# A change to a kernel

A Trainium2 kernel in raw Bass. Each change is traced through the code before it is run; then its result is given, and at the end why.

## The kernel

This version passes the check below. Parts that the changes do not touch are left out, as marked.

~~~python
from contextlib import ExitStack
import concourse.bass as bass
from concourse import mybir
ALU = mybir.AluOpType
ACT = mybir.ActivationFunctionType
AX_X = mybir.AxisListType.X
F32 = mybir.dt.float32
F32R = mybir.dt.float32r
BF16 = mybir.dt.bfloat16
I32 = mybir.dt.int32
U32 = mybir.dt.uint32
P = 128
LN_EPS = 1e-5
LO = 64
OH_TILES = 16
GROUP = 7
RINGS = 5
TILE = 256
U_SLOT = 10
ROUTE_SLOT = 15
PLACE_SLOT = 18
GNN_LOADS = 15
SIGNALS = """
    dst_in small_in gnn_in zeroed numbers consts prep_done spare_sent bias_moved rows_zeroed
    beta_bc_ready beta_w1 w1_in b1_in b1_ready b2_in mix_ps mix_copied mix_ready wrg_ready
    w2_high w2_low onehot onehot_used degree sqrt_in sqrt_out feats_ready feat_kept
    pool_step dve_step
    hid_ps hid_ready gnn_ps x1_ready stats_ready var_ready std_ready norm_ready
    u_ready ut_ps ut_ready logit_ps logits_read mask_ready pos_ps dest_ready fill_ready table_ready
    pads_sent wcur_high wcur_ready
    xt_ps xth_ready xt_ready meta_step meta_ready tanh_ready weight_ready h_ps h_ready hth_ready htl_ready
    y_ps yb_ready y_ready y_sent carried
""".split()
def later(s, d):
    return not isinstance(s, int) or s >= d
def gnn_ffn_kernel(nc, x, dst, node_vec, g_wdeg, g_bdeg, g_wbet, g_bbet, g_wclo, g_bclo, g_weig, g_beig,
                   g_w1, g_b1, g_w2, g_b2, gamma, beta, wr, br, w1, b1, w2, b2, out):
    N, D = x.shape
    E, _, H = w1.shape
    n_edges = dst.shape[0]
    KD, KH = D // P, H // P
    EW = KD * H
    TILES = -(-N // P)
    TAIL = N - (TILES - 1) * P
    GROUPS = TILES // GROUP
    assert GROUPS * GROUP == TILES and RINGS < GROUPS <= RINGS + 2 and D == 256 and H == 512 and E == 8
    assert KH * D == EW
    NPAD = TILES * P
    HI = NPAD // LO
    EP = 125
    ECOLS = n_edges // EP
    CHUNKS = ECOLS // OH_TILES
    assert EP * ECOLS == n_edges and CHUNKS * OH_TILES == ECOLS and CHUNKS % 2 == 0
    REGION = NPAD + TILE
    ROW = D + 3
    SLOT_TILES = (2 * N + E * (TILE - 1)) // TILE
    SPARE_AT = E * REGION
    assert SLOT_TILES % 4 == 0
    with ExitStack() as ctx:
        def sb(name, shape, dt):
            return ctx.enter_context(nc.sbuf_tensor(name, shape, dt))
        def sem(name):
            return ctx.enter_context(nc.semaphore(name))
        ctx.enter_context(nc.allow_low_precision(reason="sums of row numbers are exact integers in float32"))
        ctx.enter_context(nc.allow_non_contiguous_dma(reason="a few short vectors are laid over partitions"))
        feat_dram = nc.dram_tensor("feat_dram", (5, NPAD), F32).ap()
        routed = nc.dram_tensor("routed", (SPARE_AT + TILE, ROW), F32).ap()
        w1r = sb("w1r", [P, E * EW], F32)
        w2h = sb("w2h", [P, E * EW], F32R)
        w2l = sb("w2l", [P, E * EW], F32R)
        b1t = sb("b1t", [P, E * KH], F32)
        b1_raw = sb("b1_raw", [P, E * KH], F32)
# ... lines 73 to 93 left out
        hbuf = sb("hbuf", [P, 2, KH, TILE], F32)
        hth = sb("hth", [P, 2, KH, TILE], F32R)
        htl = sb("htl", [P, 2, KH, TILE], F32R)
        w1cur = sb("w1cur", [P, 2, 2, EW], F32R)
# ... lines 98 to 103 left out
        gb = sb("gb", [P, 2, KD], F32)
# ... lines 105 to 128 left out
        ARENA = 13184
        arena = sb("arena", [P, ARENA], F32)
        def view(at, words):
            assert at + words <= ARENA
            return arena[:, at:at + words]
        RW = GROUP * ROW
        ring = [view(r * RW, RW).rearrange("p (j r) -> p j r", r=ROW) for r in range(RINGS)]
        at_feat = RINGS * RW
# ... lines 137 to 142 left out
        u_t = view(at_ut, 2 * D).rearrange("p (b k n) -> p b k n", b=2, k=KD)
# ... lines 144 to 156 left out
        used = [RW]
        def hist(words):
            used[0] += words
            assert used[0] <= RINGS * RW
            return view(used[0] - words, words)
        oh_hi = hist(2 * HI * OH_TILES // 2).bitcast(BF16).rearrange("p (b j t) -> p b j t", b=2, t=OH_TILES)
        oh_lo = hist(2 * LO * OH_TILES // 2).bitcast(BF16).rearrange("p (b j t) -> p b j t", b=2, t=OH_TILES)
        num_hi = hist(HI * OH_TILES // 2).bitcast(BF16).rearrange("p (j t) -> p j t", t=OH_TILES)
        num_lo = hist(LO * OH_TILES // 2).bitcast(BF16).rearrange("p (j t) -> p j t", t=OH_TILES)
        dst_hi = hist(ECOLS // 2).bitcast(BF16)
        dst_lo = hist(ECOLS // 2).bitcast(BF16)
        dst_i = hist(ECOLS).bitcast(I32)
        hi_i = hist(ECOLS).bitcast(I32)
        lo_i = hist(ECOLS).bitcast(I32)
        at_b2 = 3 * RW
        at_cmp = at_gt
        assert at_b2 + E * D <= RINGS * RW
# ... lines 174 to 178 left out
        bank = [ctx.enter_context(nc.psum_tensor(f"bank{i}", [P, 512], F32)) for i in range(8)]
        S = {}
# ... lines 181 to 190 left out
        def node_parts(dram, first, count):
            whole = count if first + count < TILES else count - 1
            parts = [(P, slice(0, whole), dram[first * P:(first + whole) * P, :].rearrange("(j p) d -> p j d", p=P))]
            if whole < count:
                parts.append((TAIL, whole, dram[(first + whole) * P:N, :]))
            return parts
        FIRST_PART = 4
        def store_of(t):
            g, j = divmod(t, GROUP)
            return (0, 16 * g + 16) if j < FIRST_PART else (1, 16 * g + (16 if g + 1 < GROUPS else 32))
        def u_tiles(slot):
            found = []
            for g in range(GROUPS):
                n = slot - GROUP * g - U_SLOT
                if 0 <= n < (GROUP + 1) // 2:
                    found += [GROUP * g + j for j in (2 * n, 2 * n + 1) if j < GROUP]
            return found
        LAST_SLOT = GROUP * (GROUPS - 1) + PLACE_SLOT
        @block.sync
        def _(sp):
            sp.dma_start(dst_i[0:EP, :], dst.rearrange("(p c) -> p c", c=ECOLS)).then_inc(S["dst_in"], 16)
            sp.dma_start(gb[:, 0, :], gamma.rearrange("(k p) -> p k", p=P)).then_inc(S["small_in"], 16)
            sp.dma_start(gb[:, 1, :], beta.rearrange("(k p) -> p k", p=P)).then_inc(S["small_in"], 16)
            for b in range(2):
                sp.dma_start(stage[b].rearrange("p (k d) -> p k d", k=KH), w2_dram[b]).then_inc(stage_w2[b], 16)
            sp.dma_start(wr_raw, wr.rearrange("(k p) e -> p k e", p=P)).then_inc(S["gnn_in"], 16)
            sp.dma_start(w1g, g_w1.rearrange("(k p) h -> p k h", p=P)).then_inc(S["gnn_in"], 16)
# ... lines 218 to 233 left out
            def load_x(g):
                for rows, j, part in node_parts(x, GROUP * g, GROUP):
                    sp.dma_start(ring[g % RINGS][0:rows, j, 0:D], part).then_inc(x_in[g % RINGS], 16)
            def load_features(g):
                sp.dma_start(feat[0:5, g % 2, :], feat_dram[:, g * GROUP * P:(g + 1) * GROUP * P]).then_inc(feat_in[g % 2], 16)
            load_x(0)
            with sp.Fori(1, E // 2) as i:
                for b in range(2):
                    sp.wait_ge(S["w2_low"], 2 * i + b - 1)
                    sp.dma_start(stage[b].rearrange("p (k d) -> p k d", k=KH),
                                 w2_dram[bass.ds(2 * i + b, 1)].rearrange("a p k d -> p (a k) d")).then_inc(stage_w2[b], 16)
            for k in range(KD):
                sp.dma_start(w1r[:, :].rearrange("p (e k h) -> p e k h", e=E, k=KD)[:, :, k, :],
                             w1[:, k * P:(k + 1) * P, :].rearrange("e p h -> p e h")).then_inc(S["w1_in"], 16)
            sp.wait_ge(S["feats_ready"], 1)
            sp.dma_start(feat_dram.rearrange("f (h l) -> h f l", l=LO), fw[:, 0:5, :]).then_inc(S["feat_kept"], 16)
            load_x(1)
            sp.wait_ge(S["feat_kept"], 16)
# ... lines 252 to 276 left out
            def load_slot(s, b):
                row = sp.value_load(slot_row[0:1, bass.ds(s, 1)], min_val=0, max_val=SPARE_AT)
                sp.dma_start(xg[:, b, :, :], routed[bass.ds(row, TILE), :].rearrange("(p h) r -> p h r", h=2)).then_inc(xg_in[b], 16)
# ... lines 280 to 299 left out
            def then(ins):
                steps[0] += 1
                ins.then_inc(S["pool_step"], 1)
                pool.wait_ge(S["pool_step"], steps[0])
# ... lines 304 to 322 left out
                pool.tensor_copy(beta_bc[:, k, :], gb[:, 1, k:k + 1].to_broadcast([P, P])).then_inc(S["beta_bc_ready"], 1)
# ... lines 324 to 350 left out
            pool.tensor_tensor(mix[0:5, :], mix[0:5, :], mix_bias, ALU.add).then_inc(S["mix_ready"], 1)
# ... lines 352 to 364 left out
            def send_y(s, q):
                pool.wait_ge(S["y_ready"], 2 * s + 2)
                if later(s, 1):
                    pool.wait_ge(S["y_sent"], 32 * s)
                pool.wait_ge(S["carried"], s + 1)
                pool.tensor_tensor(fence[:], fence[:], fence[:], ALU.add).then_inc(S["carried"], 1)
                for h in range(2):
                    pool.indirect_dma_start(out=out[:, :], out_offset=bass.IndirectOffsetOnAxis(y_row[:, q, h:h + 1], 0),
                                            in_=ybuf[:, q % 2, h, :], in_offset=None,
                                            compute_op=ALU.add).then_inc(S["y_sent"], 16)
# ... lines 375 to 384 left out
        def _(act):
            with act.Fori(0, E // 2) as i:
                for b in range(2):
                    act.wait_ge(stage_w2[b], 16 * i + 16)
                    act.copy(w2h[:, bass.ds((2 * i + b) * EW, EW)], stage[b]).then_inc(S["w2_high"], 1)
            act.wait_ge(S["small_in"], 32)
            act.wait_ge(S["gnn_in"], 16 * GNN_LOADS)
            for k in range(KD):
                act.activation(wr_g[:, k, :], wr_raw[:, k, :], ACT.Copy, scale=gb[:, 0, k:k + 1]).then_inc(S["wrg_ready"], 1)
            act.wait_ge(S["mix_ps"], 2)
            act.copy(mix[0:5, :], bank[2][0:5, 0:D]).then_inc(S["mix_copied"], 1)
            act.copy(br_bc[:], bank[3][:, 0:E]).then_inc(S["mix_copied"], 1)
            act.wait_ge(S["sqrt_in"], 1)
            act.activation(fw[:, 6, :], fw[:, 9, :], ACT.Sqrt).then_inc(S["sqrt_out"], 1)
            for slot in range(LAST_SLOT):
                if slot < TILES:
                    t = slot
                    act.wait_ge(S["hid_ps"], t + 1)
                    if t >= 2:
                        act.wait_ge(S["gnn_ps"], t - 1)
                    act.activation(g_t[:, t % 2, :, :], bank[4 + t % 2][:, 0:KD * P].rearrange("p (k n) -> p k n", k=KD),
                                   ACT.Relu).then_inc(S["hid_ready"], 1)
                g, rest = divmod(slot - (GROUP + 1), GROUP)
                if rest == 0 and 0 <= g < GROUPS:
                    act.wait_ge(S["var_ready"], g + 1)
                    act.activation(rt[:, 1, :], rt[:, 0, :], ACT.Sqrt).then_inc(S["std_ready"], 1)
                for t in u_tiles(slot):
                    act.wait_ge(S["ut_ps"], t + 1)
                    if t >= 2:
                        act.wait_ge(S["logit_ps"], t - 1)
                    act.copy(u_t[:, t % 2, :, :],
                             bank[2 + t % 2][:, 0:KD * P].rearrange("p (k n) -> p k n", k=KD)).then_inc(S["ut_ready"], 1)
                for t in u_tiles(slot + 1):
                    g, j = divmod(t, GROUP)
                    act.wait_ge(S["norm_ready"], g + 1)
                    q, count = store_of(t)
                    act.wait_ge(x1_kept[q], count)
                    act.activation(ring[g % RINGS][:, j, 0:D], ring[g % RINGS][:, j, 0:D], ACT.Identity,
                                   bias=nmean[:, g % RINGS, j:j + 1], scale=rstd[:, g % RINGS, j:j + 1]).then_inc(S["u_ready"], 1)
            def high_x(s, b):
                act.wait_ge(S["xt_ps"], s + 1)
                if later(s, 2):
                    act.wait_ge(S["h_ps"], KH * (s - 1))
                act.copy(xth[:, b, :, :], bank[b][:, :].rearrange("p (k n) -> p k n", k=KD)).then_inc(S["xth_ready"], 1)
            def tanh(s, b):
                act.wait_ge(S["meta_ready"], s + 1)
                if later(s, 2):
                    act.wait_ge(S["weight_ready"], s - 1)
                act.activation(half_tanh[:, b, :], lead[:, b, 1, :], ACT.Tanh, scale=0.5).then_inc(S["tanh_ready"], 1)
            def high_weights(s, b, e):
                if later(s, 2):
                    act.wait_ge(S["h_ps"], KH * (s - 1))
                for k in range(KD):
                    act.activation(w1cur[:, b, 0, k * H:(k + 1) * H], w1r[:, bass.ds(e * EW + k * H, H)], ACT.Copy,
                                   scale=gb[:, 0, k:k + 1]).then_inc(S["wcur_high"], 1)
            def gelu(s, b, m):
                act.wait_ge(S["h_ps"], KH * s + m // 2 * 2 + 2)
                if later(s, 2):
                    act.wait_ge(S["htl_ready"], 2 * (s - 1))
                act.activation(hbuf[:, b, m, :], bank[2 + 2 * b + m // 2][:, (m % 2) * TILE:(m % 2 + 1) * TILE], ACT.Gelu,
                               bias=b1cur[:, b, m:m + 1]).then_inc(S["h_ready"], 1)
            def scale_y(s, q):
                act.wait_ge(S["yb_ready"], s + 1)
                for h in range(2):
                    act.activation(ybuf[:, q % 2, h, :], ybuf[:, q % 2, h, :], ACT.Copy,
                                   scale=weight[:, q, h:h + 1]).then_inc(S["y_ready"], 1)
            def expert_step(s, q, to_come=4):
                b = q % 2
                if later(s, 2):
                    scale_y(s - 2, (q - 2) % 4)
                gelu(s, b, 0)
                gelu(s, b, 1)
                if to_come > 1:
                    tanh(s + 1, 1 - b)
                gelu(s, b, 2)
                gelu(s, b, 3)
                if to_come > 1:
                    high_x(s + 1, 1 - b)
                if to_come > 2:
                    e = act.value_load(slot_ei[0:1, bass.ds(s + 2, 1)], min_val=0, max_val=E - 1)
                    high_weights(s + 2, b, e)
            act.wait_ge(S["table_ready"], 1)
            act.wait_ge(S["w1_in"], 16 * KD)
            for s in range(2):
                e = act.value_load(slot_ei[0:1, s:s + 1], min_val=0, max_val=E - 1)
                high_weights(s, s, e)
# ... lines 471 to 482 left out
        def _(dve):
            steps = [0]
            def then(ins):
                steps[0] += 1
                ins.then_inc(S["dve_step"], 1)
                dve.wait_ge(S["dve_step"], steps[0])
# ... lines 489 to 497 left out
            dve.wait_ge(S["numbers"], 2)
            def onehots(c, b):
                cols = bass.ds(c * OH_TILES, OH_TILES)
                dve.tensor_tensor(oh_hi[0:EP, b, :, :], dst_hi[0:EP, cols].unsqueeze(1).to_broadcast([EP, HI, OH_TILES]),
                                  num_hi[0:EP, :, :], ALU.is_equal)
                dve.tensor_tensor(oh_lo[0:EP, b, :, :], dst_lo[0:EP, cols].unsqueeze(1).to_broadcast([EP, LO, OH_TILES]),
                                  num_lo[0:EP, :, :], ALU.is_equal).then_inc(S["onehot"], 1)
            onehots(0, 0)
            onehots(1, 1)
            with dve.Fori(1, CHUNKS // 2) as i:
                for b in range(2):
                    dve.wait_ge(S["onehot_used"], 2 * i + b - 1)
                    onehots(2 * i + b, b)
            dve.wait_ge(S["degree"], 1)
            dve.wait_ge(S["gnn_in"], 16 * GNN_LOADS)
            then(dve.tensor_scalar(fw[:, 0, :], bank[0][0:HI, 0:LO], 1.0 / (N - 1), None, ALU.mult))
# ... lines 514 to 525 left out
            def norm(g):
                if g:
                    dve.wait_ge(S["norm_ready"], g)
                dve.wait_ge(S["stats_ready"], GROUP * (g + 1))
                for j in range(GROUP):
                    last = dve.bn_aggr(mv[:, j, :], stats[:, g % 2, j, :])
                then(last)
                dve.tensor_scalar(rt[:, 0, :], mv[:, :, 1], 1.0 + LN_EPS, LN_EPS * LN_EPS, ALU.mult, ALU.add).then_inc(S["var_ready"], 1)
            def refine(g):
                dve.wait_ge(S["std_ready"], g + 1)
                then(dve.reciprocal(rt[:, 2, :], rt[:, 1, :]))
                then(dve.tensor_tensor(rt[:, 3, :], rt[:, 2, :], rt[:, 2, :], ALU.mult))
                then(dve.tensor_tensor(rt[:, 3, :], rt[:, 3, :], rt[:, 0, :], ALU.mult))
                then(dve.tensor_scalar(rt[:, 3, :], rt[:, 3, :], -0.5, 1.5, ALU.mult, ALU.add))
                then(dve.tensor_tensor(rstd[:, g % RINGS, :], rt[:, 3, :], rt[:, 2, :], ALU.mult))
                dve.scalar_tensor_tensor(nmean[:, g % RINGS, :], mv[:, :, 0], -1.0, rstd[:, g % RINGS, :],
                                         ALU.mult, ALU.mult).then_inc(S["norm_ready"], 1)
            wide = [P, GROUP, E]
            rev_b = rev[:, :].unsqueeze(1).to_broadcast(wide)
            def best_of(of, best, rank, onehot):
                then(dve.tensor_reduce(best[:], of[:], AX_X, ALU.max))
                then(dve.tensor_tensor(eqm[:], of[:], best[:, :].unsqueeze(2).to_broadcast(wide), ALU.is_equal))
                then(dve.tensor_tensor(eqm[:], eqm[:], rev_b, ALU.mult))
                then(dve.tensor_reduce(rank[:], eqm[:], AX_X, ALU.max))
                then(dve.tensor_tensor(onehot[:], rev_b, rank[:, :].unsqueeze(2).to_broadcast(wide), ALU.is_equal))
            def route_first(g):
                dve.wait_ge(S["logit_ps"], GROUP * (g + 1))
                dve.tensor_tensor(lg[:], bank[0][:, 0:GROUP * E].rearrange("p (j e) -> p j e", e=E),
                                  br_bc[:, :].unsqueeze(1).to_broadcast(wide), ALU.add).then_inc(S["logits_read"], 1)
                dve.wait_ge(S["logits_read"], g + 1)
                best_of(lg, m1, r1, oh1)
            def route_second(g):
                then(dve.scalar_tensor_tensor(lg2[:], oh1[:], -3e38, lg[:], ALU.mult, ALU.add))
                best_of(lg2, m2, r2, oh2)
            def route_mask(g):
                if g == GROUPS - 1:
                    dve.tensor_scalar(oh1[:, GROUP - 1, :], oh1[:, GROUP - 1, :], valid[:], None, ALU.mult)
                    then(dve.tensor_scalar(oh2[:, GROUP - 1, :], oh2[:, GROUP - 1, :], valid[:], None, ALU.mult))
                dve.tensor_tensor(both[:, GROUP:2 * GROUP, :], oh1[:], oh2[:], ALU.add).then_inc(S["mask_ready"], 1)
                r = g % RINGS
                dve.tensor_copy(ring[r][:, :, D], node_id[:, g * GROUP:(g + 1) * GROUP])
                dve.tensor_scalar(ring[r][:, :, D + 1], r1[:], -1.0, float(E), ALU.mult, ALU.add)
                dve.tensor_tensor(ring[r][:, :, D + 2], m1[:], m2[:], ALU.subtract)
            def route_places(g):
                r = g % RINGS
                dve.wait_ge(S["pos_ps"], g + 1)
                then(dve.tensor_tensor(posE[:], bank[1][:, 0:GROUP * E].rearrange("p (j e) -> p j e", e=E),
                                       fill[:, :].unsqueeze(1).to_broadcast(wide), ALU.add))
                dve.tensor_tensor(oh1[:], oh1[:], posE[:], ALU.mult)
                then(dve.tensor_tensor(oh2[:], oh2[:], posE[:], ALU.mult))
                dve.tensor_tensor(fill[:], fill[:], bank[1][:, GROUP * E:(GROUP + 1) * E], ALU.add)
                dve.tensor_reduce(dest[:, r, 0, :], oh1[:], AX_X, ALU.add)
                dve.tensor_reduce(dest[:, r, 1, :], oh2[:], AX_X, ALU.add).then_inc(S["dest_ready"], 1)
            dve.wait_ge(S["prep_done"], 1)
            dve.tensor_scalar(valid[:], node_id[:, 0:1], float(TAIL), None, ALU.is_lt)
            ROUTING = ((ROUTE_SLOT, route_first), (ROUTE_SLOT + 1, route_second), (ROUTE_SLOT + 2, route_mask),
                       (PLACE_SLOT, route_places))
# ... lines 583 to 619 left out
            then(dve.tensor_reduce(slot_f, cmp_b, AX_X, ALU.add))
            then(dve.scalar_tensor_tensor(slot_f, slot_no[:], float(TILE), slot_f, ALU.mult, ALU.add))
            dve.tensor_scalar(slot_row[:], slot_f, float(SPARE_AT), None, ALU.min).then_inc(S["table_ready"], 1)
            dve.wait_ge(S["b1_in"], 16 * KH)
            dve.wait_ge(S["beta_w1"], 1)
            dve.tensor_tensor(b1t[:], b1_raw[:], bank[4][:, 0:E * KH], ALU.add).then_inc(S["b1_ready"], 1)
            def meta(s, q, in_count):
                b = q % 2
                dve.wait_ge(xg_in[b], in_count)
                if later(s, 2):
                    dve.wait_ge(S["tanh_ready"], s - 1)
                e1, gap = xg[:, b, :, D + 1], xg[:, b, :, D + 2]
                dve.scalar_tensor_tensor(lead[:, b, 0, :], e1, slot_e[:, bass.ds(s, 1)], gap,
                                         ALU.is_equal, ALU.mult).then_inc(S["meta_step"], 1)
                if later(s, 4):
                    dve.wait_ge(S["y_sent"], 32 * (s - 3))
                dve.tensor_copy(y_row[:, q, :], xg[:, b, :, D])
                dve.wait_ge(S["meta_step"], s + 1)
                dve.scalar_tensor_tensor(lead[:, b, 1, :], lead[:, b, 0, :], 2.0, gap, ALU.mult, ALU.subtract).then_inc(S["meta_ready"], 1)
            def low_weights(s, b, e):
                if later(s, 2):
                    dve.wait_ge(S["h_ready"], KH * (s - 1))
                dve.tensor_copy(b1cur[:, b, :], b1t[:, bass.ds(e * KH, KH)])
                for k in range(KD):
                    dve.wait_ge(S["wcur_high"], KD * s + k + 1)
                    cols = slice(k * H, (k + 1) * H)
                    dve.scalar_tensor_tensor(w1cur[:, b, 1, cols], w1r[:, bass.ds(e * EW + k * H, H)], gb[:, 0, k:k + 1],
                                             w1cur[:, b, 0, cols].bitcast(F32), ALU.mult, ALU.subtract).then_inc(S["wcur_ready"], 1)
            def low_x(s, b):
                dve.wait_ge(S["xth_ready"], s + 1)
                dve.tensor_tensor(xtl[:, b, :, :], bank[b][:, :].rearrange("p (k n) -> p k n", k=KD),
                                  xth[:, b, :, :].bitcast(F32), ALU.subtract).then_inc(S["xt_ready"], 1)
            def split_h(s, b, half):
                m = slice(2 * half, 2 * half + 2)
                dve.wait_ge(S["h_ready"], KH * s + 2 * half + 2)
                if later(s, 2):
                    dve.wait_ge(S["y_ps"], 2 * (s - 1))
                dve.tensor_copy(hth[:, b, m, :], hbuf[:, b, m, :]).then_inc(S["hth_ready"], 1)
                dve.wait_ge(S["hth_ready"], 2 * s + half + 1)
                dve.tensor_tensor(htl[:, b, m, :], hbuf[:, b, m, :], hth[:, b, m, :].bitcast(F32),
                                  ALU.subtract).then_inc(S["htl_ready"], 1)
            def softmax(s, q):
                dve.wait_ge(S["tanh_ready"], s + 1)
                if later(s, 4):
                    dve.wait_ge(S["y_ready"], 2 * (s - 3))
                dve.tensor_scalar(weight[:, q, :], half_tanh[:, q % 2, :], 0.5, 0.5, ALU.mult, ALU.add).then_inc(S["weight_ready"], 1)
            def bias_y(s, q, e):
                dve.wait_ge(S["y_ps"], 2 * s + 2)
                dve.wait_ge(S["weight_ready"], s + 1)
                if later(s, 2):
                    dve.wait_ge(S["y_sent"], 32 * (s - 1))
                b = q % 2
                dve.tensor_tensor(ybuf[:, b, :, :], bank[6 + b][:, :].rearrange("p (h d) -> p h d", h=2),
                                  b2_bc[:, bass.ds(e * D, D)].unsqueeze(1).to_broadcast([P, 2, D]),
                                  ALU.add).then_inc(S["yb_ready"], 1)
            def expert_step(s, q, next_in, last=False):
                b = q % 2
                if later(s, 2):
                    e = dve.value_load(slot_ei[0:1, bass.ds(s - 2, 1)], min_val=0, max_val=E - 1)
                    bias_y(s - 2, (q - 2) % 4, e)
                if not last:
                    e = dve.value_load(slot_ei[0:1, bass.ds(s + 1, 1)], min_val=0, max_val=E - 1)
                    meta(s + 1, (q + 1) % 4, next_in)
                    low_weights(s + 1, 1 - b, e)
                split_h(s, b, 0)
                if not last:
                    low_x(s + 1, 1 - b)
                split_h(s, b, 1)
                if not last:
                    softmax(s + 1, (q + 1) % 4)
            dve.wait_ge(S["w1_in"], 16 * KD)
            dve.wait_ge(S["b1_ready"], 1)
            dve.wait_ge(S["table_ready"], 1)
            e = dve.value_load(slot_ei[0:1, 0:1], min_val=0, max_val=E - 1)
# ... lines 694 to 713 left out
        def _(pe):
            pe.wait_ge(S["zeroed"], 1)
            zero_b = zeros.bitcast(BF16)
            pe.matmul(bank[0][0:HI, 0:LO], zero_b[0:EP, 0:HI], zero_b[0:EP, 0:LO], start=True, stop=False)
            with pe.Fori(0, CHUNKS // 2) as i:
                for b in range(2):
                    pe.wait_ge(S["onehot"], 2 * i + b + 1)
                    for t in range(OH_TILES):
                        mm = pe.matmul(bank[0][0:HI, 0:LO], oh_hi[0:EP, b, :, t], oh_lo[0:EP, b, :, t], start=False, stop=False)
                    mm.then_inc(S["onehot_used"], 1)
            pe.matmul(bank[0][0:HI, 0:LO], zero_b[0:EP, 0:HI], zero_b[0:EP, 0:LO], start=False, stop=True).then_inc(S["degree"], 1)
            pe.wait_ge(S["gnn_in"], 16 * GNN_LOADS)
            for k in range(KD):
                mm = pe.matmul(bank[2][0:5, 0:D], vec_w[:, k, :], w1g[:, k, :], start=(k == 0), stop=(k == KD - 1))
            mm.then_inc(S["mix_ps"], 1)
            pe.wait_ge(S["beta_bc_ready"], KD)
            for k in range(KD):
                mm = pe.matmul(bank[3][:, 0:E], beta_bc[:, k, :], wr_raw[:, k, :], start=(k == 0), stop=(k == KD - 1))
            mm.then_inc(S["mix_ps"], 1)
            def hidden(t):
                g, j = divmod(t, GROUP)
                if j == 0:
                    pe.wait_ge(feat_in[g % 2], 16 * (g // 2 + 1))
                if t >= 2:
                    pe.wait_ge(S["hid_ready"], t - 1)
                for k in range(KD):
                    mm = pe.matmul(bank[4 + t % 2][:, k * P:(k + 1) * P], mix[0:5, k * P:(k + 1) * P],
                                   feat[0:5, g % 2, j * P:(j + 1) * P], start=True, stop=True)
                mm.then_inc(S["hid_ps"], 1)
            def gnn_out(t):
                pe.wait_ge(S["hid_ready"], t + 1)
                if t >= 2:
                    pe.wait_ge(S["x1_ready"], t - 1)
                o = bank[6 + t % 2][:, 0:D]
                pe.matmul(o, three[:, :], b2g, start=True, stop=False)
                for k in range(KD):
                    mm = pe.matmul(o, g_t[:, t % 2, k, :], w2g[:, k, :], start=False, stop=(k == KD - 1))
                mm.then_inc(S["gnn_ps"], 1)
            def turn_u(t):
                g, j = divmod(t, GROUP)
                pe.wait_ge(S["u_ready"], t + 1)
                if t >= 2:
                    pe.wait_ge(S["ut_ready"], t - 1)
                for k in range(KD):
                    mm = pe.transpose(bank[2 + t % 2][:, k * P:(k + 1) * P], ring[g % RINGS][:, j, k * P:(k + 1) * P], ident[:, :])
                mm.then_inc(S["ut_ps"], 1)
            def logits(t):
                g, j = divmod(t, GROUP)
                pe.wait_ge(S["ut_ready"], t + 1)
                if j == 0 and g:
                    pe.wait_ge(S["logits_read"], g)
                for k in range(KD):
                    mm = pe.matmul(bank[0][:, j * E:(j + 1) * E], u_t[:, t % 2, k, :], wr_g[:, k, :],
                                   start=(k == 0), stop=(k == KD - 1))
                mm.then_inc(S["logit_ps"], 1)
            def places(g):
                pe.wait_ge(S["mask_ready"], g + 1)
                m = both[:, :, :].rearrange("p j e -> p (j e)")
                for d in range(GROUP + 1):
                    mm = pe.matmul(bank[1][:, 0:(GROUP + 1) * E], (ones if d else below)[:, :],
                                   m[:, (GROUP - d) * E:(2 * GROUP + 1 - d) * E], start=(d == 0), stop=(d == GROUP))
                mm.then_inc(S["pos_ps"], 1)
            pe.wait_ge(S["prep_done"], 1)
            pe.wait_ge(S["mix_ready"], 1)
            pe.wait_ge(S["wrg_ready"], KD)
            for slot in range(LAST_SLOT + 1):
                if slot < TILES:
                    hidden(slot)
                for t in u_tiles(slot):
                    turn_u(t)
                if 1 <= slot <= TILES:
                    gnn_out(slot - 1)
                for t in u_tiles(slot - 1):
                    logits(t)
                g, rest = divmod(slot - PLACE_SLOT, GROUP)
                if g >= 0 and rest == 0:
                    places(g)
            pe.wait_ge(S["hid_ready"], TILES)
            pe.wait_ge(S["w1_in"], 16 * KD)
            for e in range(E):
                for m in range(KH):
                    for k in range(KD):
                        at = e * EW + k * H + m * P
                        mm = pe.matmul(bank[4][:, e * KH + m:e * KH + m + 1], w1r[:, at:at + P], gb[:, 1, k:k + 1],
                                       start=(k == 0), stop=(k == KD - 1))
            mm.then_inc(S["beta_w1"], 1)
            def turn_x(s, b, in_count):
                pe.wait_ge(xg_in[b], in_count)
                if later(s, 2):
                    pe.wait_ge(S["xt_ready"], s - 1)
                for h in range(2):
                    for k in range(KD):
                        mm = pe.transpose(bank[b][:, k * TILE + h * P:k * TILE + (h + 1) * P],
                                          xg[:, b, h, k * P:(k + 1) * P], ident[:, :])
                mm.then_inc(S["xt_ps"], 1)
            def layer1(s, b):
                pe.wait_ge(S["xt_ready"], s + 1)
                pe.wait_ge(S["wcur_ready"], 2 * s + 2)
                if later(s, 2):
                    pe.wait_ge(S["h_ready"], KH * (s - 1))
                for m in range(KH):
                    o = bank[2 + 2 * b + m // 2][:, (m % 2) * TILE:(m % 2 + 1) * TILE]
                    for k in range(KD):
                        cols = slice(k * H + m * P, k * H + (m + 1) * P)
                        pe.matmul(o, w1cur[:, b, 0, cols], xth[:, b, k, :], start=(k == 0), stop=False)
                        pe.matmul(o, w1cur[:, b, 0, cols], xtl[:, b, k, :], start=False, stop=False)
                        mm = pe.matmul(o, w1cur[:, b, 1, cols], xth[:, b, k, :], start=False, stop=(k == KD - 1))
                    mm.then_inc(S["h_ps"], 1)
            def layer2(s, b):
                e = pe.value_load(slot_ei[0:1, bass.ds(s, 1)], min_val=0, max_val=E - 1)
                pe.wait_ge(S["htl_ready"], 2 * s + 2)
                if later(s, 2):
                    pe.wait_ge(S["yb_ready"], s - 1)
                for h in range(2):
                    o = bank[6 + b][:, h * D:(h + 1) * D]
                    tok = slice(h * P, (h + 1) * P)
                    for k in range(KH):
                        high = w2h[:, bass.ds(e * EW + k * D, D)]
                        low = w2l[:, bass.ds(e * EW + k * D, D)]
                        pe.matmul(o, hth[:, b, k, tok], high, start=(k == 0), stop=False)
                        pe.matmul(o, hth[:, b, k, tok], low, start=False, stop=False)
                        mm = pe.matmul(o, htl[:, b, k, tok], high, start=False, stop=(k == KH - 1))
                    mm.then_inc(S["y_ps"], 1)
            def expert_step(s, q, next_in, last=False):
                b = q % 2
                layer1(s, b)
                if not last:
                    turn_x(s + 1, 1 - b, next_in)
                if later(s, 1):
                    layer2(s - 1, 1 - b)
            pe.wait_ge(S["table_ready"], 1)
            pe.wait_ge(S["b1_ready"], 1)
            turn_x(0, 0, 16)
            for q in range(2):
                expert_step(q, q, 16 * ((q + 1) // 2 + 1))
# ... lines 849 to 855 left out
_INS = ["x", "dst", "node_vec", "L0_gnn_W_deg", "L0_gnn_b_deg", "L0_gnn_W_bet", "L0_gnn_b_bet", "L0_gnn_W_clo",
        "L0_gnn_b_clo", "L0_gnn_W_eig", "L0_gnn_b_eig", "L0_gnn_W1", "L0_gnn_b1", "L0_gnn_W2", "L0_gnn_b2",
        "L0_ffn_gamma", "L0_ffn_beta", "L0_ffn_Wr", "L0_ffn_br", "L0_ffn_W1", "L0_ffn_b1", "L0_ffn_W2", "L0_ffn_b2"]
def kernel(**inputs):
# ... lines 860 to 865 left out
    for name in _INS:
        a = _np.ascontiguousarray(inputs[name])
        arrays[f"in_{name}_dram"] = a
        args.append(nc.dram_tensor(f"in_{name}_dram", a.shape, _mybir.dt.from_np(a.dtype), kind="ExternalInput").ap())
    n, d = inputs["x"].shape
    args.append(nc.dram_tensor("out_0_dram", (n + TILE, d), _mybir.dt.float32, kind="ExternalOutput").ap())
# ... lines 872 to 875 left out
~~~

## The check

Each version is built for the chip and then run in the instruction-level simulator with its race detector on. The run must end, and the outputs must be finite and agree with the reference within bounds. A version can fail by a data race, a semaphore race, a deadlock, NaN or inf, wrong values, a read of memory that it has not written, or a refusal by the build. The simulator fills memory that was never written with NaN and refuses most reads of bytes that still belong to an earlier tile.

## Change 1, to the kernel above

~~~diff
--- before.py
+++ after.py
@@ -16,19 +16,19 @@
 GROUP = 7
 RINGS = 5
 TILE = 256
-U_SLOT = 10
-ROUTE_SLOT = 15
-PLACE_SLOT = 18
+U_SLOT = 9
+ROUTE_SLOT = 13
+PLACE_SLOT = 16
 GNN_LOADS = 15
 SIGNALS = """
     dst_in small_in gnn_in zeroed numbers consts prep_done spare_sent bias_moved rows_zeroed
-    beta_bc_ready beta_w1 w1_in b1_in b1_ready b2_in mix_ps mix_copied mix_ready wrg_ready
+    beta_bc_ready beta_w1 w1_in w1_scaled b1_in b1_ready b2_in mix_ps mix_copied mix_ready wrg_ready
     w2_high w2_low onehot onehot_used degree sqrt_in sqrt_out feats_ready feat_kept
     pool_step dve_step
     hid_ps hid_ready gnn_ps x1_ready stats_ready var_ready std_ready norm_ready
     u_ready ut_ps ut_ready logit_ps logits_read mask_ready pos_ps dest_ready fill_ready table_ready
     pads_sent wcur_high wcur_ready
-    xt_ps xth_ready xt_ready meta_step meta_ready tanh_ready weight_ready h_ps h_ready hth_ready htl_ready
+    xt_ps xth_ready xt_ready meta_step meta_ready tanh_ready weight_ready h_ps h_ready hth_first hth_second htl_ready
     y_ps yb_ready y_ready y_sent carried
 """.split()
 def later(s, d):
@@ -50,7 +50,7 @@
     EP = 125
     ECOLS = n_edges // EP
     CHUNKS = ECOLS // OH_TILES
-    assert EP * ECOLS == n_edges and CHUNKS * OH_TILES == ECOLS and CHUNKS % 2 == 0
+    assert EP * ECOLS == n_edges and CHUNKS * OH_TILES == ECOLS and CHUNKS == 6 * E + 2
     REGION = NPAD + TILE
     ROW = D + 3
     SLOT_TILES = (2 * N + E * (TILE - 1)) // TILE
@@ -157,17 +157,18 @@
         used = [RW]
         def hist(words):
             used[0] += words
-            assert used[0] <= RINGS * RW
+            assert used[0] <= at_feat + 12 * LO
             return view(used[0] - words, words)
-        oh_hi = hist(2 * HI * OH_TILES // 2).bitcast(BF16).rearrange("p (b j t) -> p b j t", b=2, t=OH_TILES)
-        oh_lo = hist(2 * LO * OH_TILES // 2).bitcast(BF16).rearrange("p (b j t) -> p b j t", b=2, t=OH_TILES)
+        oh_hi = hist(4 * HI * OH_TILES // 2).bitcast(BF16).rearrange("p (b j t) -> p b j t", b=4, t=OH_TILES)
+        at_dst = used[0]
+        oh_lo = hist(4 * LO * OH_TILES // 2).bitcast(BF16).rearrange("p (b j t) -> p b j t", b=4, t=OH_TILES)
         num_hi = hist(HI * OH_TILES // 2).bitcast(BF16).rearrange("p (j t) -> p j t", t=OH_TILES)
         num_lo = hist(LO * OH_TILES // 2).bitcast(BF16).rearrange("p (j t) -> p j t", t=OH_TILES)
         dst_hi = hist(ECOLS // 2).bitcast(BF16)
         dst_lo = hist(ECOLS // 2).bitcast(BF16)
-        dst_i = hist(ECOLS).bitcast(I32)
-        hi_i = hist(ECOLS).bitcast(I32)
-        lo_i = hist(ECOLS).bitcast(I32)
+        dst_i = view(at_dst, ECOLS).bitcast(I32)
+        lo_i = view(at_dst + ECOLS, ECOLS).bitcast(I32)
+        hi_i = view(at_dst - ECOLS, ECOLS).bitcast(I32)
         at_b2 = 3 * RW
         at_cmp = at_gt
         assert at_b2 + E * D <= RINGS * RW
@@ -211,6 +212,9 @@
             sp.dma_start(dst_i[0:EP, :], dst.rearrange("(p c) -> p c", c=ECOLS)).then_inc(S["dst_in"], 16)
             sp.dma_start(gb[:, 0, :], gamma.rearrange("(k p) -> p k", p=P)).then_inc(S["small_in"], 16)
             sp.dma_start(gb[:, 1, :], beta.rearrange("(k p) -> p k", p=P)).then_inc(S["small_in"], 16)
+            for k in range(KD):
+                sp.dma_start(w1r[:, :].rearrange("p (e k h) -> p e k h", e=E, k=KD)[:, :, k, :],
+                             w1[:, k * P:(k + 1) * P, :].rearrange("e p h -> p e h")).then_inc(S["w1_in"], 16)
             for b in range(2):
                 sp.dma_start(stage[b].rearrange("p (k d) -> p k d", k=KH), w2_dram[b]).then_inc(stage_w2[b], 16)
             sp.dma_start(wr_raw, wr.rearrange("(k p) e -> p k e", p=P)).then_inc(S["gnn_in"], 16)
@@ -242,9 +246,6 @@
                     sp.wait_ge(S["w2_low"], 2 * i + b - 1)
                     sp.dma_start(stage[b].rearrange("p (k d) -> p k d", k=KH),
                                  w2_dram[bass.ds(2 * i + b, 1)].rearrange("a p k d -> p (a k) d")).then_inc(stage_w2[b], 16)
-            for k in range(KD):
-                sp.dma_start(w1r[:, :].rearrange("p (e k h) -> p e k h", e=E, k=KD)[:, :, k, :],
-                             w1[:, k * P:(k + 1) * P, :].rearrange("e p h -> p e h")).then_inc(S["w1_in"], 16)
             sp.wait_ge(S["feats_ready"], 1)
             sp.dma_start(feat_dram.rearrange("f (h l) -> h f l", l=LO), fw[:, 0:5, :]).then_inc(S["feat_kept"], 16)
             load_x(1)
@@ -394,9 +395,20 @@
             act.wait_ge(S["mix_ps"], 2)
             act.copy(mix[0:5, :], bank[2][0:5, 0:D]).then_inc(S["mix_copied"], 1)
             act.copy(br_bc[:], bank[3][:, 0:E]).then_inc(S["mix_copied"], 1)
+            with act.Fori(0, E) as e:
+                act.wait_ge(S["beta_w1"], e + 1)
+                for k in range(KD):
+                    part = w1r[:, bass.ds(e * EW + k * H, H)]
+                    act.activation(part, part, ACT.Copy, scale=gb[:, 0, k:k + 1]).then_inc(S["w1_scaled"], 1)
             act.wait_ge(S["sqrt_in"], 1)
             act.activation(fw[:, 6, :], fw[:, 9, :], ACT.Sqrt).then_inc(S["sqrt_out"], 1)
             for slot in range(LAST_SLOT):
+                for t in u_tiles(slot - 1):
+                    act.wait_ge(S["ut_ps"], t + 1)
+                    if t >= 2:
+                        act.wait_ge(S["logit_ps"], t - 1)
+                    act.copy(u_t[:, t % 2, :, :],
+                             bank[2 + t % 2][:, 0:KD * P].rearrange("p (k n) -> p k n", k=KD)).then_inc(S["ut_ready"], 1)
                 if slot < TILES:
                     t = slot
                     act.wait_ge(S["hid_ps"], t + 1)
@@ -409,12 +421,6 @@
                     act.wait_ge(S["var_ready"], g + 1)
                     act.activation(rt[:, 1, :], rt[:, 0, :], ACT.Sqrt).then_inc(S["std_ready"], 1)
                 for t in u_tiles(slot):
-                    act.wait_ge(S["ut_ps"], t + 1)
-                    if t >= 2:
-                        act.wait_ge(S["logit_ps"], t - 1)
-                    act.copy(u_t[:, t % 2, :, :],
-                             bank[2 + t % 2][:, 0:KD * P].rearrange("p (k n) -> p k n", k=KD)).then_inc(S["ut_ready"], 1)
-                for t in u_tiles(slot + 1):
                     g, j = divmod(t, GROUP)
                     act.wait_ge(S["norm_ready"], g + 1)
                     q, count = store_of(t)
@@ -434,15 +440,18 @@
             def high_weights(s, b, e):
                 if later(s, 2):
                     act.wait_ge(S["h_ps"], KH * (s - 1))
-                for k in range(KD):
-                    act.activation(w1cur[:, b, 0, k * H:(k + 1) * H], w1r[:, bass.ds(e * EW + k * H, H)], ACT.Copy,
-                                   scale=gb[:, 0, k:k + 1]).then_inc(S["wcur_high"], 1)
+                act.copy(w1cur[:, b, 0, :], w1r[:, bass.ds(e * EW, EW)]).then_inc(S["wcur_high"], 1)
             def gelu(s, b, m):
                 act.wait_ge(S["h_ps"], KH * s + m // 2 * 2 + 2)
                 if later(s, 2):
                     act.wait_ge(S["htl_ready"], 2 * (s - 1))
                 act.activation(hbuf[:, b, m, :], bank[2 + 2 * b + m // 2][:, (m % 2) * TILE:(m % 2 + 1) * TILE], ACT.Gelu,
                                bias=b1cur[:, b, m:m + 1]).then_inc(S["h_ready"], 1)
+            def high_h(s, b):
+                act.wait_ge(S["h_ready"], KH * s + 2)
+                if later(s, 2):
+                    act.wait_ge(S["y_ps"], 2 * (s - 1))
+                act.copy(hth[:, b, 0:2, :], hbuf[:, b, 0:2, :]).then_inc(S["hth_first"], 1)
             def scale_y(s, q):
                 act.wait_ge(S["yb_ready"], s + 1)
                 for h in range(2):
@@ -454,6 +463,7 @@
                     scale_y(s - 2, (q - 2) % 4)
                 gelu(s, b, 0)
                 gelu(s, b, 1)
+                high_h(s, b)
                 if to_come > 1:
                     tanh(s + 1, 1 - b)
                 gelu(s, b, 2)
@@ -464,7 +474,7 @@
                     e = act.value_load(slot_ei[0:1, bass.ds(s + 2, 1)], min_val=0, max_val=E - 1)
                     high_weights(s + 2, b, e)
             act.wait_ge(S["table_ready"], 1)
-            act.wait_ge(S["w1_in"], 16 * KD)
+            act.wait_ge(S["w1_scaled"], KD * E)
             for s in range(2):
                 e = act.value_load(slot_ei[0:1, s:s + 1], min_val=0, max_val=E - 1)
                 high_weights(s, s, e)
@@ -502,12 +512,15 @@
                                   num_hi[0:EP, :, :], ALU.is_equal)
                 dve.tensor_tensor(oh_lo[0:EP, b, :, :], dst_lo[0:EP, cols].unsqueeze(1).to_broadcast([EP, LO, OH_TILES]),
                                   num_lo[0:EP, :, :], ALU.is_equal).then_inc(S["onehot"], 1)
-            onehots(0, 0)
-            onehots(1, 1)
-            with dve.Fori(1, CHUNKS // 2) as i:
-                for b in range(2):
-                    dve.wait_ge(S["onehot_used"], 2 * i + b - 1)
-                    onehots(2 * i + b, b)
+            for b in range(4):
+                onehots(b, b)
+            with dve.Fori(1, CHUNKS // 4) as i:
+                for b in range(4):
+                    dve.wait_ge(S["onehot_used"], 4 * i + b - 3)
+                    onehots(4 * i + b, b)
+            for c in range(CHUNKS - 2, CHUNKS):
+                dve.wait_ge(S["onehot_used"], c - 3)
+                onehots(c, c % 4)
             dve.wait_ge(S["degree"], 1)
             dve.wait_ge(S["gnn_in"], 16 * GNN_LOADS)
             then(dve.tensor_scalar(fw[:, 0, :], bank[0][0:HI, 0:LO], 1.0 / (N - 1), None, ALU.mult))
@@ -576,6 +589,9 @@
                 dve.tensor_tensor(fill[:], fill[:], bank[1][:, GROUP * E:(GROUP + 1) * E], ALU.add)
                 dve.tensor_reduce(dest[:, r, 0, :], oh1[:], AX_X, ALU.add)
                 dve.tensor_reduce(dest[:, r, 1, :], oh2[:], AX_X, ALU.add).then_inc(S["dest_ready"], 1)
+            dve.wait_ge(S["b1_in"], 16 * KH)
+            dve.wait_ge(S["beta_w1"], E)
+            dve.tensor_tensor(b1t[:], b1_raw[:], bank[4][:, 0:E * KH], ALU.add).then_inc(S["b1_ready"], 1)
             dve.wait_ge(S["prep_done"], 1)
             dve.tensor_scalar(valid[:], node_id[:, 0:1], float(TAIL), None, ALU.is_lt)
             ROUTING = ((ROUTE_SLOT, route_first), (ROUTE_SLOT + 1, route_second), (ROUTE_SLOT + 2, route_mask),
@@ -620,9 +636,6 @@
             then(dve.tensor_reduce(slot_f, cmp_b, AX_X, ALU.add))
             then(dve.scalar_tensor_tensor(slot_f, slot_no[:], float(TILE), slot_f, ALU.mult, ALU.add))
             dve.tensor_scalar(slot_row[:], slot_f, float(SPARE_AT), None, ALU.min).then_inc(S["table_ready"], 1)
-            dve.wait_ge(S["b1_in"], 16 * KH)
-            dve.wait_ge(S["beta_w1"], 1)
-            dve.tensor_tensor(b1t[:], b1_raw[:], bank[4][:, 0:E * KH], ALU.add).then_inc(S["b1_ready"], 1)
             def meta(s, q, in_count):
                 b = q % 2
                 dve.wait_ge(xg_in[b], in_count)
@@ -640,22 +653,21 @@
                 if later(s, 2):
                     dve.wait_ge(S["h_ready"], KH * (s - 1))
                 dve.tensor_copy(b1cur[:, b, :], b1t[:, bass.ds(e * KH, KH)])
-                for k in range(KD):
-                    dve.wait_ge(S["wcur_high"], KD * s + k + 1)
-                    cols = slice(k * H, (k + 1) * H)
-                    dve.scalar_tensor_tensor(w1cur[:, b, 1, cols], w1r[:, bass.ds(e * EW + k * H, H)], gb[:, 0, k:k + 1],
-                                             w1cur[:, b, 0, cols].bitcast(F32), ALU.mult, ALU.subtract).then_inc(S["wcur_ready"], 1)
+                dve.wait_ge(S["wcur_high"], s + 1)
+                dve.tensor_tensor(w1cur[:, b, 1, :], w1r[:, bass.ds(e * EW, EW)], w1cur[:, b, 0, :].bitcast(F32),
+                                  ALU.subtract).then_inc(S["wcur_ready"], 1)
             def low_x(s, b):
                 dve.wait_ge(S["xth_ready"], s + 1)
                 dve.tensor_tensor(xtl[:, b, :, :], bank[b][:, :].rearrange("p (k n) -> p k n", k=KD),
                                   xth[:, b, :, :].bitcast(F32), ALU.subtract).then_inc(S["xt_ready"], 1)
             def split_h(s, b, half):
                 m = slice(2 * half, 2 * half + 2)
-                dve.wait_ge(S["h_ready"], KH * s + 2 * half + 2)
-                if later(s, 2):
-                    dve.wait_ge(S["y_ps"], 2 * (s - 1))
-                dve.tensor_copy(hth[:, b, m, :], hbuf[:, b, m, :]).then_inc(S["hth_ready"], 1)
-                dve.wait_ge(S["hth_ready"], 2 * s + half + 1)
+                if half:
+                    dve.wait_ge(S["h_ready"], KH * s + KH)
+                    if later(s, 2):
+                        dve.wait_ge(S["y_ps"], 2 * (s - 1))
+                    dve.tensor_copy(hth[:, b, m, :], hbuf[:, b, m, :]).then_inc(S["hth_second"], 1)
+                dve.wait_ge(S["hth_second" if half else "hth_first"], s + 1)
                 dve.tensor_tensor(htl[:, b, m, :], hbuf[:, b, m, :], hth[:, b, m, :].bitcast(F32),
                                   ALU.subtract).then_inc(S["htl_ready"], 1)
             def softmax(s, q):
@@ -687,7 +699,7 @@
                 split_h(s, b, 1)
                 if not last:
                     softmax(s + 1, (q + 1) % 4)
-            dve.wait_ge(S["w1_in"], 16 * KD)
+            dve.wait_ge(S["w1_scaled"], KD * E)
             dve.wait_ge(S["b1_ready"], 1)
             dve.wait_ge(S["table_ready"], 1)
             e = dve.value_load(slot_ei[0:1, 0:1], min_val=0, max_val=E - 1)
@@ -715,13 +727,14 @@
             pe.wait_ge(S["zeroed"], 1)
             zero_b = zeros.bitcast(BF16)
             pe.matmul(bank[0][0:HI, 0:LO], zero_b[0:EP, 0:HI], zero_b[0:EP, 0:LO], start=True, stop=False)
-            with pe.Fori(0, CHUNKS // 2) as i:
-                for b in range(2):
-                    pe.wait_ge(S["onehot"], 2 * i + b + 1)
-                    for t in range(OH_TILES):
-                        mm = pe.matmul(bank[0][0:HI, 0:LO], oh_hi[0:EP, b, :, t], oh_lo[0:EP, b, :, t], start=False, stop=False)
-                    mm.then_inc(S["onehot_used"], 1)
-            pe.matmul(bank[0][0:HI, 0:LO], zero_b[0:EP, 0:HI], zero_b[0:EP, 0:LO], start=False, stop=True).then_inc(S["degree"], 1)
+            def count(c, b):
+                pe.wait_ge(S["onehot"], c + 1)
+                for t in range(OH_TILES):
+                    mm = pe.matmul(bank[0][0:HI, 0:LO], oh_hi[0:EP, b, :, t], oh_lo[0:EP, b, :, t], start=False, stop=False)
+                mm.then_inc(S["onehot_used"], 1)
+            with pe.Fori(0, 4) as i:
+                for b in range(4):
+                    count(4 * i + b, b)
             pe.wait_ge(S["gnn_in"], 16 * GNN_LOADS)
             for k in range(KD):
                 mm = pe.matmul(bank[2][0:5, 0:D], vec_w[:, k, :], w1g[:, k, :], start=(k == 0), stop=(k == KD - 1))
@@ -730,6 +743,19 @@
             for k in range(KD):
                 mm = pe.matmul(bank[3][:, 0:E], beta_bc[:, k, :], wr_raw[:, k, :], start=(k == 0), stop=(k == KD - 1))
             mm.then_inc(S["mix_ps"], 1)
+            pe.wait_ge(S["w1_in"], 16 * KD)
+            for e in range(E):
+                for b in range(4):
+                    count(16 + 4 * e + b, b)
+                for m in range(KH):
+                    for k in range(KD):
+                        at = e * EW + k * H + m * P
+                        mm = pe.matmul(bank[4][:, e * KH + m:e * KH + m + 1], w1r[:, at:at + P], gb[:, 1, k:k + 1],
+                                       start=(k == 0), stop=(k == KD - 1))
+                mm.then_inc(S["beta_w1"], 1)
+            for c in range(CHUNKS - 2, CHUNKS):
+                count(c, c % 4)
+            pe.matmul(bank[0][0:HI, 0:LO], zero_b[0:EP, 0:HI], zero_b[0:EP, 0:LO], start=False, stop=True).then_inc(S["degree"], 1)
             def hidden(t):
                 g, j = divmod(t, GROUP)
                 if j == 0:
@@ -774,29 +800,21 @@
                                    m[:, (GROUP - d) * E:(2 * GROUP + 1 - d) * E], start=(d == 0), stop=(d == GROUP))
                 mm.then_inc(S["pos_ps"], 1)
             pe.wait_ge(S["prep_done"], 1)
+            pe.wait_ge(S["b1_ready"], 1)
             pe.wait_ge(S["mix_ready"], 1)
             pe.wait_ge(S["wrg_ready"], KD)
             for slot in range(LAST_SLOT + 1):
                 if slot < TILES:
                     hidden(slot)
-                for t in u_tiles(slot):
-                    turn_u(t)
                 if 1 <= slot <= TILES:
                     gnn_out(slot - 1)
                 for t in u_tiles(slot - 1):
                     logits(t)
+                for t in u_tiles(slot):
+                    turn_u(t)
                 g, rest = divmod(slot - PLACE_SLOT, GROUP)
                 if g >= 0 and rest == 0:
                     places(g)
-            pe.wait_ge(S["hid_ready"], TILES)
-            pe.wait_ge(S["w1_in"], 16 * KD)
-            for e in range(E):
-                for m in range(KH):
-                    for k in range(KD):
-                        at = e * EW + k * H + m * P
-                        mm = pe.matmul(bank[4][:, e * KH + m:e * KH + m + 1], w1r[:, at:at + P], gb[:, 1, k:k + 1],
-                                       start=(k == 0), stop=(k == KD - 1))
-            mm.then_inc(S["beta_w1"], 1)
             def turn_x(s, b, in_count):
                 pe.wait_ge(xg_in[b], in_count)
                 if later(s, 2):
@@ -808,7 +826,7 @@
                 mm.then_inc(S["xt_ps"], 1)
             def layer1(s, b):
                 pe.wait_ge(S["xt_ready"], s + 1)
-                pe.wait_ge(S["wcur_ready"], 2 * s + 2)
+                pe.wait_ge(S["wcur_ready"], s + 1)
                 if later(s, 2):
                     pe.wait_ge(S["h_ready"], KH * (s - 1))
                 for m in range(KH):
@@ -842,7 +860,6 @@
                 if later(s, 1):
                     layer2(s - 1, 1 - b)
             pe.wait_ge(S["table_ready"], 1)
-            pe.wait_ge(S["b1_ready"], 1)
             turn_x(0, 0, 16)
             for q in range(2):
                 expert_step(q, q, 16 * ((q + 1) // 2 + 1))
~~~

### Trace

1. Inventory, in diff order.
- Slots: `U_SLOT` 10→9, `ROUTE_SLOT` 15→13, `PLACE_SLOT` 18→16. New semaphores `w1_scaled`, `hth_first`, `hth_second`; `hth_ready` goes.
- `CHUNKS == 6 * E + 2`. Histogram views get four buffers; `dst_i`, `lo_i`, `hi_i` alias the one-hot buffers.
- SP: `w1r` loads move to the front.
- ACT: in-place scaling of `w1r`; `u_t` copies go ahead of Relu; one `high_weights` copy; new `high_h`.
- DVE: four-deep one-hots; `b1t` add moved ahead of the slot loop; one low-weight subtract; `split_h` halves differ; final wait on `w1_scaled`.
- PE: `count`, with beta matmuls (bank 4) between; `degree` later; turn_u after logits; waits on `hid_ready`, `w1_in` and `b1_ready` removed or moved; `wcur_ready` is s+1.

2. Shapes. `CHUNKS` must be 50, so ECOLS is 800 and there are 100000 edges. GROUPS is 6 or 7. With 42 tiles the passing `SLOT_TILES % 4 == 0` leaves only N 5249 to 5251, and with 49 nearly every N from 6148; 49 tiles, HI=98 and SLOT_TILES=56 are taken as likely. The old assert only required even CHUNKS, and the dataset size is not printed, so CHUNKS=50 is not proved here; at about 6250 nodes it means sixteen edges a node, which is plausible.

3. Arena. RW=7*259=1813 and RINGS*RW=9065. `oh_hi` takes 4*98*16/2=3136 words, 1813 to 4949. `oh_lo` ends at 6997, `num_hi` at 7781, `num_lo` at 8293, `dst_hi` at 8693, `dst_lo` at 9093. The limit is 9065+768=9833, so the assert holds. `dst_lo` goes 28 words beyond `at_feat`. What lies there is left out. The printed users that could are `feat`, loaded after `feat_kept`, and `fw`, first printed write after `dve.wait_ge(S["degree"], 1)`; `degree` follows every one-hot.

4. Do the aliases destroy indices still needed? `dst_i` is 4949–5749 and `lo_i` 5749–6549, both inside `oh_lo`; `hi_i` is 4149–4949, the end of `oh_hi`. The one-hots read only `dst_hi`, `dst_lo` and the number tables, which overlap none of these. The conversions are in left-out lines ahead of the one-hots, and the one-hots need their results, so the integer copies are dead by then.

5. One-hot ring. Chunks 0–3 are written without a wait. In the loop i=1, b=0 writes chunk 4 after `onehot_used` 1, and i=11, b=3 writes chunk 47 after 44. Tail chunks 48 and 49 use buffers 0 and 1 after 45 and 46, the ends of chunks 44 and 45. PE counts 0–15 in four trips, 16–47 in eight experts, then 48–49: fifty in all. Each waits for `c + 1`. The buffers agree mod 4.

6. PSUM during the histogram. Bank 0's group stays open while banks 2, 3 and 4 get `start=True`. The Trainium skill (PSUM) states that `first_mm` clears only its own bank, so bank 0 keeps its bits. In bank 4 each column's two matmuls finish before the next start, so clearing bits does no harm to completed columns.

7. Does ACT scale `w1r` before PE has read it? PE increments `beta_w1` on the last matmul of expert e; ACT waits `e + 1`, then scales that expert's two halves. The Trainium skill (TensorE) states that matmuls complete in program order. Sixteen increments match `KD * E`. ACT's first `w1cur` copies and DVE's subtract both follow `wait_ge(S["w1_scaled"], KD * E)`. The scaled matrix splits into high and remainder, the same sum as before; `gb` on PE is covered by `beta_bc_ready`, whose producer reads `gb`.

8. Start-up cycle? PE after chunk 15 needs `gnn_in`, `beta_bc_ready`, `w1_in`; none of the printed producers awaits `degree`. ACT's loop needs `beta_w1`, from PE, which needs only one-hots. `sqrt_in` follows `degree`, which follows all beta matmuls. No cycle in these lines.

9. `b1t` is added before the slot loop after `b1_in` and `beta_w1 >= E`. PE then waits `b1_ready` before `hidden(0)` overwrites bank 4. Could the `b1` load be issued later than the first slots? Its issuing line is left out; if it stood behind the slot loop's stores, this would hang. Nothing printed shows that.

10. Slots. `u_tiles(9)` is {0,1} and `u_tiles(12)` is {6}. At ACT slot 9 come Relu(9) and identities 0,1; PE slot 9 ends with turn_u(0,1); ACT slot 10 starts with their copies, before Relu(10); PE slot 10 does hidden(10), gnn_out(9), logits(0,1). Copy 2 at ACT slot 11 needs `logit_ps` 1, given at PE slot 10. turn_u(2) needs `ut_ready` 1, given at ACT slot 10. Last: u tile 48 is at slot 54, its copy at ACT slot 55, below LAST_SLOT=58.

11. Route. logits(6) is at PE slot 13, where `route_first(0)` waits for 7. gnn_out(12) ahead of it needs `x1_ready` 11, which DVE's earlier slots give if it lags at most two tiles. Mask is at 15, places at PE slot 16. There turn_u(7) comes first and needs `norm_ready` 2. Could DVE sit in `route_places(0)` before `refine(1)`? ACT's square root for group 1 is at slot 15; the DVE slot order is left out, so the cycle is not shown.

12. Split of h. `high_h` waits `h_ready` 4s+2, met by the two Gelus just issued, then `y_ps` 2(s-1), the end of layer2(s-2). DVE half 0 waits `hth_first` s+1, which carries both waits; half 1 waits `h_ready` 4s+4 and `y_ps`. For s=2 these are 10, 2, 3 and 12. PE's `htl_ready` 2s+2 covers both `hth` halves through DVE's waits. Gelu(s+2) overwrites `hbuf` after `htl_ready` 2s+2, by which both readers are done.

13. Weights. `wcur_high` rises once a step, DVE waits s+1, `wcur_ready` s+1, layer1 s+1: 1, 2, 56 at steps 0, 1, 55. Overwriting `w1cur[:, b, 0]` waits `h_ps` 4(s-1), the end of layer1(s-2). The full-width operands are plain SBUF float32 and float32r, the kind already used by `w2h` and `htl`.

14. Removed `hid_ready` wait: layer1(1) writes banks 4 and 5, and gnn_out(48) already waited `hid_ready` 49. Banks 2 and 3 are freed by logits(48), which waits `ut_ready` 49.

15. Weighing. No printed line gives a fault. The riskiest new access is ACT's in-place write of `w1r`, closed by `act.wait_ge(S["beta_w1"], e + 1)`. Remaining doubt is a hang over the unseen `b1` load or DVE slot order. The forecast is a pass.

Verdict before the run: it passes the check (chance of passing: 76 in 100).

### Result

The version passed the check.

## Why change 1 passed

A near version failed with a semaphore race:

~~~text
SemaphoreRace: Activation (I-1501) increments semaphore 162:s_hth_ready from 2 to 3 and is not ordered after DVE (I-2851)'s wait for it >= 2, which can be met by DVE (I-2849) (incremented it to 2) and also by this update: on hardware the wait may pass after either.
~~~

From that version to this one:

~~~diff
--- before.py
+++ after.py
@@ -29,5 +29,5 @@
     u_ready ut_ps ut_ready logit_ps logits_read mask_ready pos_ps dest_ready fill_ready table_ready
     pads_sent wcur_high wcur_ready
-    xt_ps xth_ready xt_ready meta_step meta_ready tanh_ready weight_ready h_ps h_ready hth_ready htl_ready
+    xt_ps xth_ready xt_ready meta_step meta_ready tanh_ready weight_ready h_ps h_ready hth_first hth_second htl_ready
     y_ps yb_ready y_ready y_sent carried
 """.split()
@@ -452,5 +452,5 @@
                 if later(s, 2):
                     act.wait_ge(S["y_ps"], 2 * (s - 1))
-                act.copy(hth[:, b, 0:2, :], hbuf[:, b, 0:2, :]).then_inc(S["hth_ready"], 1)
+                act.copy(hth[:, b, 0:2, :], hbuf[:, b, 0:2, :]).then_inc(S["hth_first"], 1)
             def scale_y(s, q):
                 act.wait_ge(S["yb_ready"], s + 1)
@@ -667,6 +667,6 @@
                     if later(s, 2):
                         dve.wait_ge(S["y_ps"], 2 * (s - 1))
-                    dve.tensor_copy(hth[:, b, m, :], hbuf[:, b, m, :]).then_inc(S["hth_ready"], 1)
-                dve.wait_ge(S["hth_ready"], 2 * s + half + 1)
+                    dve.tensor_copy(hth[:, b, m, :], hbuf[:, b, m, :]).then_inc(S["hth_second"], 1)
+                dve.wait_ge(S["hth_second" if half else "hth_first"], s + 1)
                 dve.tensor_tensor(htl[:, b, m, :], hbuf[:, b, m, :], hth[:, b, m, :].bitcast(F32),
                                   ALU.subtract).then_inc(S["htl_ready"], 1)
~~~

The delicate place is the split of `hth` between two engines: ACT copies the first half in `high_h`, DVE the second in `split_h`. In the near version both counted on `hth_ready`, and DVE waited for `2 * s + half + 1`. At s=0, half=1 that is 2, meant to be DVE's own copy.

ACT's step-1 `high_h` is the next ACT increment. It follows `gelu(1, ...)`, hence `layer1(1)`, hence `xt_ready` 2, which DVE signals in `low_x(1)`. DVE issues `low_x` before `split_h(s, b, 1)`, so nothing places ACT's copy after DVE's wait, nor after DVE's own copy of the second half, which that wait counts; at s=1 its `y_ps` wait is absent. The message names this pair: ACT (I-1501) raises the count from 2 to 3, DVE (I-2849) raised it to 2, and the wait is I-2851's.

Rule: where all increments are of 1, an increment that a `wait_ge` does not count must be ordered after that wait or after the increments that the wait counts. Here each semaphore has one incrementing engine, `hth_first` ACT and `hth_second` DVE, and `dve.wait_ge(S["hth_second" if half else "hth_first"], s + 1)` is met only by that half's copy of step s. The Trainium skill (VectorE) says the DRAIN does not make a same-engine read after write safe, so the second wait is needed too. A chip run of either version: not run.

The trace in hindsight. The forecast was right. Step 12 decided it: it recounted the data waits, 10, 2, 3 and 12 at s=2, and all hold. It did not ask which engines increment each new semaphore, the point the near version fails on, so its reasons close the data hazards but not the counting hazard. Steps 3, 4, 9 and 11 rest on left-out lines, and step 2 on assumed 49 tiles and 50 chunks. The pass settles, for the simulator, that the builder's asserts hold and that neither the `b1` load nor the DVE slot order hangs.

To carry over. When half of a producer's work moves to another engine, check whether both engines now increment one semaphore, and whether the other engine's next-step increment can meet a wait meant for this step's copy.
